# A change to a kernel

A Trainium2 kernel in raw Bass. Each change is traced through the code before it is run; then its result is given, and at the end why.

## The inputs

From the reference program:

~~~python
kernel_name = 'mk_adj_ffn_d2_adj_r2_089a06'
~~~

The reference program's inputs, by name, type and shape:

~~~text
x: float32 [128, 128, 128]
adj: float32 [128, 128]
L0_gnn_W: float32 [128, 128]
L0_gnn_a: float32 [256, 1]
L0_ffn_gate_w: float32 [128, 16]
L0_ffn_gate_b: float32 [16]
L0_ffn_w1: float32 [16, 128, 256]
L0_ffn_w2: float32 [16, 128, 256]
L0_ffn_w3: float32 [16, 256, 128]
L1_gnn_w1_loop: float32 [128, 128]
L1_gnn_w1_neigh: float32 [128, 128]
L1_gnn_b1: float32 [128]
L1_gnn_w2_loop: float32 [128, 128]
L1_gnn_w2_neigh: float32 [128, 128]
L1_gnn_b2: float32 [128]
L1_ffn_weight: float32 [1, 8, 128, 128]
L1_ffn_proj_w: float32 [8, 128]
L1_ffn_proj_b: float32 [8]
L1_ffn_scale: float32 [1, 1, 128]
~~~

## The kernel

This version passes the check below. Parts that the changes do not touch are left out, as marked.

~~~python
import concourse.bass as bass
from concourse import mybir
from contextlib import ExitStack
# ... lines 4 to 9 stand in the diff
ACT = mybir.ActivationFunctionType
AX = mybir.AxisListType
P = 128
BATCH = 128
G = 4
NG = BATCH // G
GW = G * P
TOKENS = BATCH * P
E0 = 16
HID = 256
MT = 2 * TOKENS // P + E0
E1 = 8
PAT = 1 << E1
# ... lines 23 to 28 stand in the diff
SLOPE = 0.2
MASKED = -1e30
def steps(eng, stages, groups, ring=4):
    last = max(lag for lag, _ in stages)
# ... lines 33 to 36 left out
        for lag, work in stages:
# ... lines 38 to 48 left out
def group(q, r, ring=4):
    return ring * q + r
def as3(ap, n=G):
    return ap.rearrange("p (g c) -> p g c", g=n)
CREDIT = 4
def wait_done(eng, sem, t):
    eng.wait_ge(sem, t + (1 + CREDIT))
def wait_free(eng, sem, t, ring):
    eng.wait_ge(sem, t + (1 + CREDIT - ring))
def wait_loaded(eng, sem, q, copies=1):
    eng.wait_ge(sem, (q + 1) * (16 * copies))
def wait_stored(eng, sem, q):
    eng.wait_ge(sem, (q + 1) * 16)
# ... lines 62 to 69 stand in the diff
        ins.then_inc(self.sem, 1)
        self.eng.wait_ge(self.sem, self.base + self.n)
def alone(eng, ticks):
    eng.sem_inc(ticks, 1)
# ... lines 74 to 80 stand in the diff
        wait_free(nc.vector, used, group(q, r), 1)
        alone(nc.vector, ticks)
        for j in range(G):
            last = nc.vector.bn_stats(st[:, j, :], src[:, r, j * P:(j + 1) * P])
        last.then_inc(done, 1)
    return work
def moments(nc, ticks, st, have, mv, done):
    def work(q, r):
        wait_done(nc.vector, have, group(q, r))
        alone(nc.vector, ticks)
        for j in range(G):
            last = nc.vector.bn_aggr(mv[:, r, j, :], st[:, j, :])
        last.then_inc(done, 1)
    return work
def build(nc, xt, adj, adjT, W, WT, a12, gate_w, w12, w3, w1l, w1n, w2l, w2n, b1, b2, rows, wgt, projT, out):
    ctx = ExitStack()
    scope = [ctx]
    taken = set()
    def sb(name, shape, dt=F32):
        name = f"{name}_{len(taken)}" if name in taken else name
        taken.add(name)
        return scope[-1].enter_context(nc.sbuf_tensor(name, shape, dt))
    stage_sems = []
    def sem(name):
        stage_sems.append(nc.alloc_semaphore(name=name))
        return stage_sems[-1]
    def end_stage():
        nc.clear_and_free_semaphores(stage_sems)
        stage_sems.clear()
        nc.all_engine_barrier()
    ticks = {}
    for name in ("pool", "vector", "scalar", "tensor", "sync"):
        ticks[name] = ctx.enter_context(nc.semaphore(f"{name}_ticks"))
    vt, pt = ticks["vector"], ticks["pool"]
    def sems(name, n=4):
        return [sem(f"{name}{i}") for i in range(n)]
    with ctx:
        x1_d = nc.dram_tensor("x1_d", [P, BATCH * P], F32, kind="Internal").ap()
# ... lines 119 to 134 stand in the diff
        zeros_bf = sb("zeros_bf", [P, P], BF16)
# ... lines 136 to 143 stand in the diff
        row_id = sb("row_id", [P, 1])
        mask = sb("mask", [P, P], BF16)
# ... lines 146 to 157 left out
        scale = rows_b[:, E0 + E1:]
# ... lines 159 to 163 left out
        b2_s = sb("b2_s", [1, P])
# ... lines 165 to 172 stand in the diff
        wsum_hi = sb("wsum_hi", [P, 16, P])
        s_ld, s_pc, s_vc, s_mm = sem("const_loaded"), sem("pool_consts"), sem("vector_consts"), sem("const_mm")
        loads = [(W_s, W), (WT_s, WT), (a12_s, a12), (adj_s, adj), (adjT_s, adjT), (gw_s, gate_w), (rows_s, rows),
# ... lines 176 to 181 stand in the diff
                for dst, src in loads:
                    sp.dma_start(dst[:, :], src).then_inc(s_ld, 16)
                sp.dma_start(wgt_s[:, :, :], wgt).then_inc(s_ld, 16)
            @block.gpsimd
            def _(pool):
# ... lines 187 to 189 left out
                pool.memset(not_before[:, :], 1.0)
                pool.memset(ones_row[:, :], 1.0)
                pool.memset(mhalf[:, :], -0.5)
# ... lines 193 to 200 stand in the diff
                pool.affine_select(out=before[:, :], in_=before[:, :], compare_op=ALU.is_ge, fill=1.0, base=0,
                                   pattern=[[-1, P]], channel_multiplier=1)
# ... lines 203 to 209 stand in the diff
                v = nc.vector
# ... lines 211 to 235 left out
            def _(pe):
                pe.wait_ge(s_ld, 16 * (len(loads) + 1))
                pe.wait_ge(s_pc, 2)
                nc.tensor.matmul(psum[0][:, 0:2], WT_s[:, :], a12_s[:, :], start=True, stop=True).then_inc(s_mm, 1)
                nc.tensor.matmul(psum[1][:, 0:E0 + E1 + P], ones_row[:, :], rows_s[:, :], start=True, stop=True).then_inc(s_mm, 1)
# ... lines 241 to 250 left out
        a_st, a_maxs2, a_maxs, a_leaky, a_inv, a_st2, a_top, a_idx, a_kept = [sem("a_" + n) for n in (
            "x_stats max_s2 max_s leaky_max inverse_sum x1_stats top_values top_experts top_kept").split()]
# ... lines 253 to 258 stand in the diff
        rmax, shift, rsum = sb("rmax", [P, 3, G]), sb("shift", [P, 4, 2, G]), sb("rsum", [P, 4, G])
        pos, neg = sb("pos", [P, 2, GW]), sb("neg", [P, 2, GW])
        att, attT = sb("att", [P, 2, GW]), sb("attT", [P, 2, GW])
# ... lines 262 to 265 left out
        with nc.Block() as block:
            @block.sync
            def _(sp):
# ... lines 269 to 345 left out
                def shifts(q, r):
                    t = group(q, r)
                    wait_done(dve, a_leaky, t)
                    wait_free(dve, a_exp, t, 4)
                    v.tensor_tensor(shift[:, r, 0, :], s1_of(r), rmax[:, 2, :], ALU.subtract)
                    v.scalar_tensor_tensor(shift[:, r, 1, :], s1_of(r), SLOPE, rmax[:, 2, :], ALU.mult, ALU.subtract).then_inc(a_max, 1)
# ... lines 352 to 518 left out
        oh = [sb(f"oh{k}", [P, E0, BATCH]) for k in range(2)]
        both, cum, rank = sb("both", [P, E0, BATCH]), sb("cum", [P, E0, BATCH]), sb("rank", [P, E0, BATCH])
        ends, tot, tot_bf = sb("ends", [P, E0 + 1]), sb("tot", [P, E0]), sb("tot_bf", [P, E0], BF16)
        need_i, need, last_tile, off = sb("need_i", [P, E0], I32), sb("need", [P, E0]), sb("last_tile", [P, E0]), sb("off", [P, E0])
        endcol, inside = sb("endcol", [E0, 1]), sb("inside", [E0, MT], BF16)
        slot_f = sb("slot_f", [P, BATCH, 2])
        lo_i, hi_i = sb("lo_i", [P, BATCH, 2], I32), sb("hi_i", [P, BATCH, 2], I32)
        lo, hi = sb("lo", [P, BATCH, 2]), sb("hi", [P, BATCH, 2])
        lo_row, lo_graph, hi_sign = sb("lo_row", [P, 4, 2, P], BF16), sb("lo_graph", [P, 4, 2, P], BF16), sb("hi_sign", [P, 4, 2, MT + 1], BF16)
# ... lines 528 to 535 stand in the diff
            def _(sp):
# ... lines 537 to 539 left out
                sp.wait_ge(r_z, 1)
                for i in range(ZC):
                    sp.dma_start(sorted_z[:, i, :], zeros[:, :]).then_inc(s_w, 16)
                sp.wait_ge(s_w, 16 * (2 + ZC))
            @block.gpsimd
            def _(pool):
                pool.memset(zeros[:, :], 0.0).then_inc(r_z, 1)
                pool.wait_ge(r_wh, 1)
                pool.tensor_tensor(w12_lo[:, :, :], w12_s[:, :, :], w12_hi[:, :, :].bitcast(F32), ALU.subtract).then_inc(r_wl, 1)
            @block.scalar
            def _(act):
# ... lines 551 to 654 left out
        ix = sb("ix", [P, 4, TE], I32)
        xg, yo = sb("xg", [P, 4, TE, P]), sb("yo", [P, 4, TE, P])
        xT_hi, xT_lo, m_xh = sb("xT_hi", [P, 4, TE, P], F32R), sb("xT_lo", [P, 4, TE, P], F32R), sem("m_xT_hi")
        gate, hid, hidT = sb("gate", [P, 4, TE, HID]), sb("hid", [P, 4, TE, HID]), sb("hidT", [P, 4, TE, HID])
        bx, bh, bt, by = [psum[0], psum[1]], [[psum[2], psum[3]], [psum[4], psum[5]]], psum[6], psum[7]
        with nc.Block() as block:
# ... lines 661 to 764 left out
            def _(sp):
# ... lines 766 to 772 left out
                steps(sp, [(0, store)], EG)
                for r in range(4):
                    sp.wait_ge(y_st[r], 16 * (EG // 4 + 1))
# ... lines 776 to 810 stand in the diff
                    alone(sp, ticks["sync"])
                    sp.dma_start(xa[:, r, :], x1_d[:, bass.ds(t * GW, GW)]).then_inc(c_x1[r], 16)
                def store_x(q, r):
                    t = group(q, r)
# ... lines 815 to 833 stand in the diff
                    alone(pool, pt)
                    pool.tensor_copy(ix8[:, r, :], slot[:, bass.ds(t * G, G), :].rearrange("p g k -> p (g k)")).then_inc(c_ix, 1)
                    wait_done(pool, c_ix, t)
                    alone(pool, pt)
# ... lines 838 to 849 stand in the diff
                def combine1(q, r):
# ... lines 851 to 869 stand in the diff
                        wait_done(dve, root_done, group(q, r))
                        v.reciprocal(ve_[:, r, :], ve_[:, r, :]).then_inc(done, 1)
                    return work
                def shifts(rstd_done, mv_, ve_, nb_, done):
                    def work(q, r):
                        wait_done(dve, rstd_done, group(q, r))
                        v.scalar_tensor_tensor(nb_[:, r, :], mv_[:, r, :, 0], -1.0, ve_[:, r, :], ALU.mult, ALU.mult).then_inc(done, 1)
                    return work
                def half(q, r):
# ... lines 879 to 882 left out
                def add_x3(q, r):
# ... lines 884 to 888 left out
                def biased(q, r):
# ... lines 890 to 892 left out
                def open_gates(q, r):
                    wait_done(dve, c_zb, group(q, r))
                    v.scalar_tensor_tensor(gbit[:, :, :], zb[:, :, :], 0.0, bits[:, :].unsqueeze(1).to_broadcast([P, G, E1]),
                                           ALU.is_gt, ALU.mult).then_inc(c_gbit, 1)
                def patterns(q, r):
                    t = group(q, r)
                    wait_done(dve, c_gbit, t)
                    v.tensor_reduce(pat[:, bass.ds(t * G, G)], gbit[:, :, :], AX.X, ALU.add).then_inc(c_pat, 1)
# ... lines 901 to 935 stand in the diff
                        t = group(q, r)
                        wait_done(act, have, t)
                        s_.activation(ve_[:, r, :], mv_[:, r, :, 1], ACT.Sqrt, bias=eps_s[:, :]).then_inc(done, 1)
                    return work
                def norm(q, r):
# ... lines 941 to 948 left out
                def copy_T(q, r):
# ... lines 950 to 958 left out
                def copy_z2(q, r):
# ... lines 960 to 963 left out
                def relu1(q, r):
# ... lines 965 to 967 left out
                    s_.activation(h1T[:, r % 2, :], bH1[:, :], ACT.Relu, bias=b1_s[:, :]).then_inc(c_h1T, 1)
                def relu2(q, r):
                    t = group(q, r)
                    wait_done(act, c_h2, t)
                    wait_free(act, c_x3r, t, 2)
                    s_.activation(rl[:, r % 2, :], bH2[:, :], ACT.Relu, scale=0.5).then_inc(c_rl, 1)
# ... lines 974 to 997 stand in the diff
                def tr(q, r):
                    t = group(q, r)
                    wait_done(pe, c_xn, t)
                    wait_free(pe, c_xnT, t, 1)
# ... lines 1002 to 1004 left out
                def first(q, r):
# ... lines 1006 to 1011 left out
                def neigh1(q, r):
# ... lines 1013 to 1026 left out
                def neigh2(q, r):
# ... lines 1028 to 1033 left out
                    mm(bH2[:, :], adjT_s[:, :], z2s[:, r % 2, :], start=False, stop=True).then_inc(c_h2, 1)
                def tr4(q, r):
                    t = group(q, r)
# ... lines 1037 to 1183 stand in the diff
        b_xT, b_y, b_yv, b_ya = [sem("b_" + n) for n in "xT y y_vector y_scalar".split()]
        scope.append(ExitStack())
        xsT, yb_s = sb("xsT", [P, 4, TG * P], BF16), sb("yb_s", [P, 4, TG, P], BF16)
# ... lines 1187 to 1192 left out
        with nc.Block() as block:
            @block.gpsimd
            def _(pool):
                for r in range(2):
                    pool.memset(spread[:, r, :, :], 0.0).then_inc(b_z, 1)
            @block.tensor
            def _(pe):
# ... lines 1200 to 1243 left out
            def _(sp):
                for r in range(4):
                    sp.sem_inc(b_st[r], 16)
                def load(q, r):
# ... lines 1248 to 1254 stand in the diff
                    wait_done(sp, b_ya, t)
                    alone(sp, ticks["sync"])
                    sp.dma_start(yb_d[bass.ds(t * (TG * P), TG * P), :].rearrange("(k p) o -> p k o", p=P),
# ... lines 1258 to 1273 left out
                def load(q, r):
                    t = group(q, r)
                    wait_free(sp, e_o, t, 4)
                    alone(sp, ticks["sync"])
                    sp.dma_start(xe[:, r, :], x2_d[:, bass.ds(t * GW, GW)]).then_inc(e_x[r], 16)
# ... lines 1279 to 1319 left out
def kernel(x, adj, L0_gnn_W, L0_gnn_a, L0_ffn_gate_w, L0_ffn_gate_b, L0_ffn_w1, L0_ffn_w2, L0_ffn_w3, L1_gnn_w1_loop,
# ... lines 1321 to 1343 left out
    for name, a in laid.items():
        a = _np.ascontiguousarray(a)
        arrays[f"in_{name}_dram"] = a
        args.append(nc.dram_tensor(f"in_{name}_dram", a.shape, _mybir.dt.from_np(a.dtype), kind="ExternalInput").ap())
    for i, (shape, dtype) in enumerate(_OUTS):
        dt = _mybir.dt.from_np(_np.dtype(dtype))
        args.append(nc.dram_tensor(f"out_{i}_dram", shape, dt, kind="ExternalOutput").ap())
# ... lines 1351 to 1353 left out
~~~

## The check

Each version is built for the chip and then run in the instruction-level simulator with its race detector on. The run must end, and the outputs must be finite and agree with the reference within bounds. A version can fail by a data race, a semaphore race, a deadlock, NaN or inf, wrong values, a read of memory that it has not written, or a refusal by the build. The simulator fills memory that was never written with NaN and refuses most reads of bytes that still belong to an earlier tile.

## Change 1, to the kernel above

~~~diff
--- before.py
+++ after.py
@@ -4,6 +4,7 @@
 F32 = mybir.dt.float32
 F32R = mybir.dt.float32r
 BF16 = mybir.dt.bfloat16
+F16 = mybir.dt.float16
 I32 = mybir.dt.int32
 U32 = mybir.dt.uint32
 ALU = mybir.AluOpType
@@ -23,6 +24,7 @@
 PB = 64
 PT = (TOKENS // PB + PAT) * PB // P
 NB = P // PB
+RW = P + 16
 TG = 8
 TE = 2
 EPS = 1e-5
@@ -62,8 +64,8 @@
 class Links:
     def __init__(self, eng, sem, per_group=0):
         self.eng, self.sem, self.per_group, self.base, self.n = eng, sem, per_group, 0, 0
-    def at(self, t):
-        self.base, self.n = t * self.per_group, 0
+    def at(self, t, n=0):
+        self.base, self.n = t * self.per_group, n
     def then(self, ins):
         self.n += 1
         assert not self.per_group or self.n <= self.per_group
@@ -74,7 +76,7 @@
 def load_indices(nc, row, limit):
     return nc.values_load_multi_w_load_instructions(
         row, engines=[mybir.EngineType.PE], min_val=0, max_val=limit - 1,
-        skip_runtime_bounds_check_because="the table counts ranges that ended, and a minimum caps it at limit - 1")[1]
+        skip_runtime_bounds_check_because="an expert is a count of ranges that ended under a minimum, a pattern is a sum of gate bits")[1]
 def stats_of(nc, ticks, src, have, st, used, done):
     def work(q, r):
         wait_done(nc.vector, have, group(q, r))
@@ -119,16 +121,16 @@
         x2_d = nc.dram_tensor("x2_d", [P, BATCH * P], F32, kind="Internal").ap()
         xn_d = nc.dram_tensor("xn_d", [TOKENS, P], F32, kind="Internal").ap()
         y_d = nc.dram_tensor("y_d", [MT * P, P], F32, kind="Internal").ap()
-        sx_d = nc.dram_tensor("sx_d", [TOKENS, P], BF16, kind="Internal").ap()
-        sorted_d = nc.dram_tensor("sorted_d", [PT * P, P], BF16, kind="Internal").ap()
+        sorted_d = nc.dram_tensor("sorted_d", [PT * P, RW], BF16, kind="Internal").ap()
         yb_d = nc.dram_tensor("yb_d", [PT * P, P], BF16, kind="Internal").ap()
         xt_v = xt.rearrange("n b f -> n (b f)")
         out_v = out.rearrange("n b f -> n (b f)")
         xn_v = xn_d.rearrange("(n b) f -> n (b f)", b=BATCH)
-        sx_v = sx_d.rearrange("(n b) f -> n (b f)", b=BATCH)
         psum = [ctx.enter_context(nc.psum_tensor(f"bank{i}", [P, 512], F32)) for i in range(8)]
         ident = sb("ident", [P, P])
         ident_bf = sb("ident_bf", [P, P], BF16)
+        ident_h = sb("ident_h", [P, P], F16)
+        step_h = sb("step_h", [P, 2 * G], F16)
         before = sb("before", [P, P], BF16)
         not_before = sb("not_before", [P, P], BF16)
         ones_bf = sb("ones_bf", [P, P], BF16)
@@ -136,8 +138,7 @@
         ones_row = sb("ones_row", [1, P])
         mhalf = sb("mhalf", [P, G])
         eps_s = sb("eps_s", [P, 1])
-        count_i = sb("count_i", [P, NB * PT], I32)
-        count = sb("count", [P, NB * PT])
+        count = sb("count", [P, MT + 1])
         count_bf = sb("count_bf", [P, 256], BF16)
         hi_zero = sb("hi_zero", [P, MT + 1], BF16)
         row_i = sb("row_i", [P, 1], I32)
@@ -165,8 +166,6 @@
         b2x = sb("b2x", [1, GW])
         projT_s = sb("projT_s", [P, E1])
         bits = sb("bits", [P, E1])
-        expert = sb("expert", [P, BATCH, 2])
-        top = sb("top", [P, BATCH, 2])
         share = sb("share", [P, BATCH, 2])
         slot = sb("slot", [P, BATCH, 2], I32)
         wsum_lo = sb("wsum_lo", [P, 16, P])
@@ -176,6 +175,7 @@
                  (w1l_s, w1l), (w1n_s, w1n), (w2l_s, w2l), (w2n_s, w2n), (b1_s, b1), (b2_s, b2), (projT_s, projT)]
         scope.append(ExitStack())
         wgt_s = sb("wgt_s", [P, E1, P])
+        count_i = sb("count_i", [P, MT + 1], I32)
         with nc.Block() as block:
             @block.sync
             def _(sp):
@@ -193,8 +193,13 @@
                 pool.memset(eps_s[:, :], EPS)
                 pool.memset(ident[:, :], 0.0)
                 pool.memset(ident_bf[:, :], 0.0)
+                pool.memset(ident_h[:, :], 0.0)
+                pool.memset(step_h[:, 0:G], 0.0)
+                pool.memset(step_h[:, G:2 * G], 1.0)
                 link.then(pool.memset(before[:, :], 0.0))
                 pool.affine_select(out=ident[:, :], in_=ident[:, :], compare_op=ALU.not_equal, fill=1.0, base=0,
+                                   pattern=[[-1, P]], channel_multiplier=1)
+                pool.affine_select(out=ident_h[:, :], in_=ident_h[:, :], compare_op=ALU.not_equal, fill=1.0, base=0,
                                    pattern=[[-1, P]], channel_multiplier=1)
                 pool.affine_select(out=ident_bf[:, :], in_=ident_bf[:, :], compare_op=ALU.not_equal, fill=1.0, base=0,
                                    pattern=[[-1, P]], channel_multiplier=1)
@@ -203,7 +208,7 @@
                 pool.affine_select(out=not_before[:, :], in_=not_before[:, :], compare_op=ALU.is_ge, fill=0.0, base=0,
                                    pattern=[[-1, P]], channel_multiplier=1)
                 pool.iota(row_i[:, :], pattern=[[0, 1]], base=0, channel_multiplier=P)
-                link.then(pool.iota(count_i[:, :], pattern=[[1, NB * PT]], base=0, channel_multiplier=0))
+                link.then(pool.iota(count_i[:, :], pattern=[[1, MT + 1]], base=0, channel_multiplier=0))
             @block.vector
             def _(dve):
                 link = Links(dve, s_vc)
@@ -253,6 +258,9 @@
         a_pa, a_pd = sem("a_link_rstd"), sem("a_link_rstd2")
         a_avu, a_lg = sem("a_av_used"), sem("a_logits")
         scope.append(ExitStack())
+        expert = sb("expert", [P, BATCH, 2])
+        top = sb("top", [P, BATCH, 2])
+        scope.append(ExitStack())
         xa, xd, xo = sb("xa", [P, 4, GW]), sb("xd", [P, 4, GW]), sb("xo", [P, 4, GW])
         stats, mv, ve = sb("stats", [P, G, 6]), sb("mv", [P, 4, G, 2]), sb("ve", [P, 4, G])
         xn, xnT, wh = sb("xn", [P, 2, GW]), sb("xnT", [P, 2, GW]), sb("wh", [P, 4, 2, 2 * (P + 2)])
@@ -528,8 +536,8 @@
         sums, twice = sb("sums", [P, MT + 1]), sb("twice", [P, MT])
         r_sign, r_hi = sem("route_sign"), sem("route_hi")
         pairs = psum[3][:, 0:MT + 1]
-        ZC = 16
-        zeros, r_z = sb("zeros", [P, PT * P // ZC], BF16), sem("zeros_set")
+        ZC = 32
+        zeros, r_z = sb("zeros", [P, PT * RW // ZC], BF16), sem("zeros_set")
         sorted_z = sorted_d.rearrange("(p z k) f -> p z (k f)", p=P, z=ZC)
         with nc.Block() as block:
             @block.sync
@@ -776,35 +784,56 @@
         end_stage()
         scope.pop().close()
         scope.pop().close()
-        c_x1, c_y, c_x3, c_sx = sems("c_x1"), sems("c_y"), sems("c_x3"), sems("c_sx")
+        scope.pop().close()
+        c_x1, c_y, c_x3 = sems("c_x1"), sems("c_y"), sems("c_x3")
         (c_ix, c_x2, c_p1, c_xn, c_tr, c_xnT, c_z, c_zs, c_h1, c_h1T, c_z2, c_z2s, c_h2, c_rl, c_xm, c_x3r, c_p2, c_xn4, c_sgn,
-         c_tr4, c_xn4T, c_gate, c_oh, c_cntA, c_cntB, c_rkA, c_rkB, c_cnt) = [sem("c_" + n) for n in (
+         c_tr4, c_xn4T, c_gate, c_oh, c_turn, c_ohT, c_cnt, c_need, c_base, c_cum, c_maps, c_look, c_same, c_rk, c_slot) = [
+             sem("c_" + n) for n in (
              "index x2 rstd xn transposed xnT z z_copied h1 h1T z2 z2_copied h2 relu xm x3 rstd3 xn3 sign transposed3 xn3T "
-             "gate onehot countA countB rankA rankB counts").split()]
+             "gate onehot onehot_turned onehotT counted new_blocks base blocks_summed maps looked_up same_pattern ranks slots").split()]
+        c_sc, c_out, c_link = sems("c_scatter"), sem("c_scattered"), sem("c_link")
+        c_wt, c_sign, c_bp = sem("c_weights_summed"), sem("c_signs"), sem("c_block_patterns")
         c_v0, c_nb, c_nb3, c_zb, c_t1, c_xs, c_st, c_x3s, c_st3, c_gbit, c_pat, c_root, c_root3 = [sem("c_" + n) for n in (
             "zeroed shift shift3 gate_biased x1_y1 x2_sum stats x3_sum stats3 gate_bits pattern root root3").split()]
         scope.append(ExitStack())
         pat = sb("pat", [P, BATCH])
-        rank1 = sb("rank1", [P, BATCH])
+        signs = sb("signs", [P, PAT, P], BF16)
+        PS = PAT // NG
+        slot1 = sb("slot1", [P, BATCH], I32)
+        block_pat = sb("block_pat", [1, NB * PT], I32)
         scope.append(ExitStack())
         ix8 = sb("ix8", [P, 4, G * 2], I32)
         xa, yg = sb("c_xa", [P, 4, GW]), sb("yg", [P, 4, G * 2, P])
-        t1, x2 = sb("t1", [P, GW]), sb("x2", [P, 4, GW])
+        x2 = sb("x2", [P, 4, GW])
         stats, mv, ve, nb = sb("stats", [P, G, 6]), sb("mv", [P, 4, G, 2]), sb("ve", [P, 4, G]), sb("nb", [P, 4, G])
         stats3, mv3, ve3, nb3 = sb("stats3", [P, G, 6]), sb("mv3", [P, 4, G, 2]), sb("ve3", [P, 4, G]), sb("nb3", [P, 4, G])
         xn, xnT, xm = sb("xn", [P, 4, GW]), sb("xnT", [P, 2, GW]), sb("xm", [P, 4, GW])
         zs, h1T, z2s, rl = sb("zs", [P, 2, GW]), sb("h1T", [P, 2, GW]), sb("z2s", [P, 2, GW]), sb("rl", [P, 2, GW])
-        x3, xn4, xn4T, sx = sb("x3", [P, 4, GW]), sb("xn4", [P, 2, GW]), sb("xn4T", [P, 2, GW]), sb("sx", [P, 4, GW], BF16)
+        x3, xn4, xn4T = sb("x3", [P, 4, GW]), sb("xn4", [P, 4, GW]), sb("xn4T", [P, 2, GW])
+        sx = sb("sx", [P, 4, G, RW // 2], I32)
         zb, gbit = sb("zb", [P, G, E1]), sb("gbit", [P, G, E1])
-        oh = sb("oh", [P, 4, G, PAT], BF16)
-        junk = sb("junk", [P, G, PAT], BF16)
+        oh, ohT = sb("oh", [P, 2, G, PAT], F16), sb("ohT", [P, 2, G, 2, P], F16)
+        junk = sb("junk", [P, G, P], BF16)
+        wt = sb("wt", [P, PS, P])
+        seen, upto, opened, blocks = sb("seen", [P, 2, 2]), sb("upto", [P, 2, 2], I32), sb("opened", [P, 2, 2]), sb("blocks", [P, 2, 1])
+        seen_i, base, new, new_end = sb("seen_i", [P, 2], I32), sb("base", [P, 2]), sb("new", [P, 2, 2], BF16), sb("new_end", [P, 2])
+        maps = sb("maps", [P, 2, 2, G, 3], F16)
+        inb, look, ahead, jump = sb("inb", [P, G]), sb("look", [P, G, 3]), sb("ahead", [P, G]), sb("jump", [P, G])
+        ix1 = sb("ix1", [P, 4, G], I32)
         bT, bZ, bH1, bZ2, bH2, bT4, bG, bR = psum
+        counted = bG[:, 64:64 + 2 * (G + 1)].rearrange("p (h c) -> p h c", h=2)
+        summed = bG[:, 96:99]
+        looked = bG[:, 128:128 + 3 * G].rearrange("p (g c) -> p g c", g=G)
+        bR_h = bR[:, :].bitcast(F16)
+        def capped(t):
+            return min(t, NG - 1) if isinstance(t, int) else t
+        def signs_of_x(r):
+            return sx[:, r, :, :].rearrange("p g c -> p (g c)").bitcast(BF16).rearrange("p (g c) -> p g c", g=G)[:, :, 0:P]
         with nc.Block() as block:
             @block.sync
             def _(sp):
                 for r in range(4):
                     sp.sem_inc(c_x3[r], 16)
-                    sp.sem_inc(c_sx[r], 16)
                 def load(q, r):
                     t = group(q, r)
                     wait_free(sp, c_x2, t, 4)
@@ -815,19 +844,17 @@
                     wait_done(sp, c_x3r, t)
                     alone(sp, ticks["sync"])
                     sp.dma_start(x2_d[:, bass.ds(t * GW, GW)], x3[:, r, :]).then_inc(c_x3[r], 16)
-                def store_s(q, r):
-                    t = group(q, r)
-                    wait_done(sp, c_sgn, t)
-                    alone(sp, ticks["sync"])
-                    sp.dma_start(sx_v[:, bass.ds(t * GW, GW)], sx[:, r, :]).then_inc(c_sx[r], 16)
-                steps(sp, [(0, load), (10, store_x), (12, store_s)], NG)
+                steps(sp, [(0, load), (10, store_x)], NG)
                 for r in range(4):
                     sp.wait_ge(c_x3[r], 16 * (NG // 4 + 1))
-                    sp.wait_ge(c_sx[r], 16 * (NG // 4 + 1))
+                first_rows = sorted_d.rearrange("(k b) c -> k b c", b=PB)[:, 0, P:P + 2].bitcast(I32)
+                wait_done(sp, c_out, NG - 1)
+                sp.dma_start(block_pat[:, :].unsqueeze(2), first_rows.rearrange("(o k) c -> o k c", o=1), allow_slow_non_contiguous=True).then_inc(c_bp, 16)
+                sp.wait_ge(c_bp, 16)
             @block.gpsimd
             def _(pool):
-                for s in (c_ix,):
-                    pool.sem_inc(s, CREDIT)
+                pool.sem_inc(c_ix, CREDIT)
+                pool.sem_inc(c_out, CREDIT)
                 def gather(q, r):
                     t = group(q, r)
                     wait_free(pool, c_x2, t, 4)
@@ -838,12 +865,23 @@
                     for c in range(2 * G):
                         pool.indirect_dma_start(yg[:, r, c, :], None, y_d,
                                                 bass.IndirectOffsetOnAxis(ap=ix8[:, r, c:c + 1], axis=0)).then_inc(c_y[r], 16)
-                steps(pool, [(0, gather)], NG)
+                def scatter(q, r):
+                    t = group(q, r)
+                    wait_done(pool, c_slot, t)
+                    wait_done(pool, c_sgn, t)
+                    alone(pool, pt)
+                    for j in range(G):
+                        pool.indirect_dma_start(sorted_d, bass.IndirectOffsetOnAxis(ap=ix1[:, r, j:j + 1], axis=0),
+                                                sx[:, r, j, :].bitcast(BF16), None).then_inc(c_sc[r], 16)
+                def scattered(q, r):
+                    pool.wait_ge(c_sc[r], (q + 1) * (16 * G))
+                    pool.sem_inc(c_out, 1)
+                steps(pool, [(17, scattered), (15, scatter), (0, gather)], NG)
             @block.vector
             def _(dve):
                 v = nc.vector
-                for s in (c_p1, c_p2, c_t1, c_xs, c_st, c_x2, c_xm, c_x3s, c_st3, c_x3r, c_zb, c_gbit, c_pat, c_oh, c_rkA, c_rkB,
-                          c_nb, c_nb3):
+                for s in (c_p1, c_p2, c_t1, c_xs, c_st, c_x2, c_xm, c_x3s, c_st3, c_x3r, c_zb, c_gbit, c_pat, c_oh,
+                          c_nb, c_nb3, c_need, c_base, c_maps, c_rk, c_slot, c_wt):
                     dve.sem_inc(s, CREDIT)
                 def cols(j):
                     return slice(j * P, (j + 1) * P)
@@ -851,19 +889,19 @@
                     t = group(q, r)
                     wait_loaded(dve, c_x1[r], q)
                     wait_loaded(dve, c_y[r], q, 2 * G)
+                    wait_free(dve, c_xm, t, 4)
                     alone(dve, vt)
                     for j in range(G):
-                        last = v.scalar_tensor_tensor(t1[:, cols(j)], yg[:, r, 2 * j, :], share[:, bass.ds(t * G + j, 1), 0],
+                        last = v.scalar_tensor_tensor(x2[:, r, cols(j)], yg[:, r, 2 * j, :], share[:, bass.ds(t * G + j, 1), 0],
                                                       xa[:, r, cols(j)], ALU.mult, ALU.add)
                     last.then_inc(c_t1, 1)
                 def combine2(q, r):
                     t = group(q, r)
                     wait_done(dve, c_t1, t)
-                    wait_free(dve, c_xm, t, 4)
                     alone(dve, vt)
                     for j in range(G):
                         last = v.scalar_tensor_tensor(x2[:, r, cols(j)], yg[:, r, 2 * j + 1, :], share[:, bass.ds(t * G + j, 1), 1],
-                                                      t1[:, cols(j)], ALU.mult, ALU.add)
+                                                      x2[:, r, cols(j)], ALU.mult, ALU.add)
                     last.then_inc(c_xs, 1)
                 def inverses(root_done, ve_, done):
                     def work(q, r):
@@ -901,35 +939,81 @@
                 def onehots(q, r):
                     t = group(q, r)
                     wait_done(dve, c_pat, t)
-                    wait_free(dve, c_cntA, t, 3)
+                    wait_free(dve, c_cnt, t, 2)
                     alone(dve, vt)
                     for j in range(G):
-                        last = v.tensor_scalar(oh[:, r, j, :], count_bf[:, :], pat[:, bass.ds(t * G + j, 1)], None, ALU.is_equal)
+                        last = v.tensor_scalar(oh[:, r % 2, j, :], count_bf[:, :], pat[:, bass.ds(t * G + j, 1)], None, ALU.is_equal)
                     last.then_inc(c_oh, 1)
-                def ranks(h, counted, done):
-                    def work(q, r):
-                        t = group(q, r)
-                        wait_done(dve, counted, t)
-                        alone(dve, vt)
-                        for j in range(2):
-                            g = t * G + 2 * h + j
-                            last = v.scalar_tensor_tensor(junk[:, 2 * h + j, :], count[:, 0:PAT], pat[:, bass.ds(g, 1)],
-                                                          bR[:, j * PAT:(j + 1) * PAT], ALU.is_equal, ALU.mult,
-                                                          accum_out=rank1[:, bass.ds(g, 1)])
-                        last.then_inc(done, 1)
-                    return work
-                v.memset(oh[:, 3, 2, :], 0.0).then_inc(c_v0, 1)
-                v.memset(oh[:, 3, 3, :], 0.0).then_inc(c_v0, 1)
-                steps(dve, [(13, ranks(0, c_cntA, c_rkA)), (8, add_x3), (4, half), (8, stats_of(nc, vt, x3, c_x3s, stats3, c_x3r, c_st3)),
-                            (12, biased), (9, inverses(c_root3, ve3, c_p2)), (1, combine1), (8, moments(nc, vt, stats3, c_st3, mv3, c_x3r)), (12, open_gates),
-                            (2, inverses(c_root, ve, c_p1)), (1, combine2),
-                            (12, patterns), (13, ranks(1, c_cntB, c_rkB)), (12, onehots),
+                link = Links(dve, c_link, 11)
+                def new_blocks(q, r):
+                    t = group(q, r)
+                    was, now = r % 2, (r + 1) % 2
+                    link.at(t)
+                    wait_done(dve, c_cnt, t)
+                    wait_free(dve, c_look, t, 2)
+                    link.then(v.tensor_tensor(seen[:, now, :], seen[:, was, :], counted[:, :, G], ALU.add))
+                    v.scalar_tensor_tensor(base[:, :], upto[:, was, :], -float(PB), seen[:, was, :], ALU.mult, ALU.add)
+                    link.then(v.tensor_scalar(seen_i[:, :], seen[:, now, :], float(PB), None, ALU.add))
+                    v.tensor_tensor(maps[:, was, :, :, 0], counted[:, :, 0:G], base[:, :].unsqueeze(2).to_broadcast([P, 2, G]), ALU.add).then_inc(c_base, 1)
+                    link.then(v.tensor_scalar(upto[:, now, :], seen_i[:, :], PB.bit_length() - 1, None, ALU.arith_shift_right))
+                    v.tensor_tensor(new[:, was, :], upto[:, now, :], upto[:, was, :], ALU.subtract).then_inc(c_need, 1)
+                def open_blocks(q, r):
+                    t = group(q, r)
+                    was, now = r % 2, (r + 1) % 2
+                    link.at(t, 3)
+                    wait_done(dve, c_need, t)
+                    wait_done(dve, c_cum, t)
+                    link.then(v.scalar_tensor_tensor(new_end[:, :], summed[:, 0:2], blocks[:, was, :], new[:, was, :], ALU.add, ALU.add))
+                    v.tensor_copy(maps[:, was, :, :, 1], opened[:, was, :].unsqueeze(2).to_broadcast([P, 2, G]))
+                    v.tensor_tensor(blocks[:, now, :], blocks[:, was, :], summed[:, 2:3], ALU.add)
+                    link.then(v.scalar_tensor_tensor(new_end[:, :], new[:, was, :], 0.0, new_end[:, :], ALU.is_gt, ALU.mult))
+                    v.tensor_tensor(opened[:, now, :], opened[:, was, :], new_end[:, :], ALU.max)
+                    v.tensor_scalar(maps[:, was, :, :, 2], summed[:, 0:2].unsqueeze(2).to_broadcast([P, 2, G]), blocks[:, was, :], None,
+                                    ALU.add).then_inc(c_maps, 1)
+                def ranks(q, r):
+                    t = group(q, r)
+                    wait_done(dve, c_same, t)
+                    for j in range(G):
+                        last = v.scalar_tensor_tensor(junk[:, j, :], bR[:, cols(j)], 1.0, not_before[:, :], ALU.mult, ALU.mult,
+                                                      accum_out=inb[:, j:j + 1])
+                    last.then_inc(c_rk, 1)
+                def slots(q, r):
+                    t = group(q, r)
+                    link.at(t, 5)
+                    wait_done(dve, c_rk, t)
+                    wait_done(dve, c_look, t)
+                    wait_free(dve, c_out, t, 4)
+                    link.then(v.tensor_copy(look[:, :, :], looked))
+                    link.then(v.tensor_tensor(ahead[:, :], look[:, :, 0], inb[:, :], ALU.add))
+                    link.then(v.tensor_tensor(jump[:, :], look[:, :, 2], look[:, :, 1], ALU.subtract))
+                    link.then(v.scalar_tensor_tensor(jump[:, :], ahead[:, :], 0.0, jump[:, :], ALU.is_ge, ALU.mult))
+                    link.then(v.tensor_tensor(jump[:, :], jump[:, :], look[:, :, 1], ALU.add))
+                    link.then(v.scalar_tensor_tensor(ix1[:, r, :], jump[:, :], float(PB), ahead[:, :], ALU.mult, ALU.add))
+                    alone(dve, vt)
+                    v.tensor_copy(sx[:, r, :, P // 2], pat[:, bass.ds(t * G, G)])
+                    v.tensor_copy(slot1[:, bass.ds(t * G, G)], ix1[:, r, :]).then_inc(c_slot, 1)
+                def sum_weights(q, r):
+                    t = group(q, r)
+                    wait_free(dve, c_sign, t, 1)
+                    alone(dve, vt)
+                    v.tensor_tensor(wt[:, :, :], wsum_lo[:, (r % 2) * PS:(r % 2 + 1) * PS, :],
+                                    wsum_hi[:, bass.ds(2 * q + r // 2, 1), :].to_broadcast([P, PS, P]), ALU.add).then_inc(c_wt, 1)
+                v.memset(sx[:, :, :, P // 2:], 0).then_inc(c_v0, 1)
+                v.memset(seen[:, 0, :], -1.0).then_inc(c_v0, 1)
+                v.memset(upto[:, 0, :], 0).then_inc(c_v0, 1)
+                v.memset(opened[:, 0, :], 0.0).then_inc(c_v0, 1)
+                v.memset(blocks[:, 0, :], 0.0).then_inc(c_v0, 1)
+                dve.wait_ge(c_v0, 5)
+                steps(dve, [(8, add_x3), (12, biased), (4, half), (14, open_blocks), (8, stats_of(nc, vt, x3, c_x3s, stats3, c_x3r, c_st3)),
+                            (14, ranks), (9, inverses(c_root3, ve3, c_p2)), (1, combine1), (12, open_gates),
+                            (8, moments(nc, vt, stats3, c_st3, mv3, c_x3r)), (14, slots),
+                            (2, inverses(c_root, ve, c_p1)), (1, combine2), (12, patterns), (12, onehots),
                             (1, stats_of(nc, vt, x2, c_xs, stats, c_x2, c_st)), (9, shifts(c_p2, mv3, ve3, nb3, c_nb3)),
-                            (2, shifts(c_p1, mv, ve, nb, c_nb)), (1, moments(nc, vt, stats, c_st, mv, c_x2))], NG)
+                            (2, shifts(c_p1, mv, ve, nb, c_nb)), (1, moments(nc, vt, stats, c_st, mv, c_x2)), (13, new_blocks), (0, sum_weights)], NG)
             @block.scalar
             def _(act):
                 s_ = nc.scalar
-                for s in (c_root, c_root3, c_xn, c_xnT, c_zs, c_z2s, c_h1T, c_rl, c_xn4, c_sgn, c_xn4T):
+                for s in (c_root, c_root3, c_xn, c_xnT, c_zs, c_z2s, c_h1T, c_rl, c_xn4, c_sgn, c_xn4T, c_ohT, c_sign):
                     act.sem_inc(s, CREDIT)
                 def roots(have, mv_, ve_, done):
                     def work(q, r):
@@ -974,24 +1058,37 @@
                 def norm4(q, r):
                     t = group(q, r)
                     wait_done(act, c_nb3, t)
-                    wait_free(act, c_tr4, t, 2)
+                    wait_free(act, c_tr4, t, 4)
+                    wait_free(act, c_sgn, t, 4)
                     for j in range(G):
                         c = slice(j * P, (j + 1) * P)
-                        last = s_.activation(xn4[:, r % 2, c], x3[:, r, c], ACT.Identity, bias=nb3[:, r, j:j + 1], scale=ve3[:, r, j:j + 1])
+                        last = s_.activation(xn4[:, r, c], x3[:, r, c], ACT.Identity, bias=nb3[:, r, j:j + 1], scale=ve3[:, r, j:j + 1])
                     last.then_inc(c_xn4, 1)
+                def sign4(q, r):
+                    t = group(q, r)
                     wait_done(act, c_xn4, t)
-                    wait_stored(act, c_sx[r], q)
-                    s_.activation(sx[:, r, :], xn4[:, r % 2, :], ACT.Sign).then_inc(c_sgn, 1)
+                    wait_free(act, c_out, t, 4)
+                    s_.activation(signs_of_x(r), as3(xn4[:, r, :]), ACT.Sign).then_inc(c_sgn, 1)
+                def onehotT(q, r):
+                    t = group(q, r)
+                    wait_done(act, c_turn, t)
+                    wait_free(act, c_look, t, 2)
+                    s_.activation(ohT[:, r % 2, :, :, :].rearrange("p g h c -> p (g h c)"), bR_h, ACT.Copy).then_inc(c_ohT, 1)
+                def sign_table(q, r):
+                    t = group(q, r)
+                    wait_done(act, c_wt, t)
+                    s_.activation(signs[:, bass.ds(t * PS, PS), :], wt[:, :, :], ACT.Sign).then_inc(c_sign, 1)
                 def copy_T4(q, r):
                     t = group(q, r)
                     wait_done(act, c_tr4, t)
                     wait_free(act, c_gate, t, 2)
                     s_.activation(xn4T[:, r % 2, :], bT4[:, :], ACT.Copy).then_inc(c_xn4T, 1)
-                steps(act, [(2, roots(c_x2, mv, ve, c_root)), (9, roots(c_x3r, mv3, ve3, c_root3)), (3, norm), (10, norm4), (7, relu2), (6, copy_z2), (5, relu1), (4, copy_z), (10, copy_T4), (3, copy_T)], NG)
+                steps(act, [(2, roots(c_x2, mv, ve, c_root)), (9, roots(c_x3r, mv3, ve3, c_root3)), (3, norm), (10, norm4), (7, relu2), (6, copy_z2), (13, sign4), (5, relu1), (4, copy_z), (13, onehotT),
+                            (10, copy_T4), (3, copy_T), (0, sign_table)], NG)
             @block.tensor
             def _(pe):
                 mm = nc.tensor.matmul
-                for s in (c_tr, c_z, c_h1, c_z2, c_h2, c_tr4, c_gate, c_cntA, c_cntB):
+                for s in (c_tr, c_z, c_h1, c_z2, c_h2, c_tr4, c_gate, c_turn, c_cnt, c_cum, c_look, c_same):
                     pe.sem_inc(s, CREDIT)
                 def cols(j):
                     return slice(j * P, (j + 1) * P)
@@ -1037,147 +1134,55 @@
                     wait_done(pe, c_xn4, t)
                     wait_free(pe, c_xn4T, t, 1)
                     for j in range(G):
-                        last = nc.tensor.transpose(bT4[:, cols(j)], xn4[:, r % 2, cols(j)], ident[:, :])
+                        last = nc.tensor.transpose(bT4[:, cols(j)], xn4[:, r, cols(j)], ident[:, :])
                     last.then_inc(c_tr4, 1)
                 def gates(q, r):
                     t = group(q, r)
                     wait_done(pe, c_xn4T, t)
                     wait_free(pe, c_zb, t, 1)
+                    wait_free(pe, c_base, t, 2)
                     for j in range(G):
                         last = mm(bG[:, j * E1:(j + 1) * E1], xn4T[:, r % 2, cols(j)], projT_s[:, :], start=True, stop=True)
                     last.then_inc(c_gate, 1)
-                def counts(r_was, h_was, r, h):
-                    a, b, c, d = oh[:, r_was, 2 * h_was, :], oh[:, r_was, 2 * h_was + 1, :], oh[:, r, 2 * h, :], oh[:, r, 2 * h + 1, :]
-                    for to, mine, whole, new in ((0, a, b, c), (1, b, c, d)):
-                        reg = bR[:, to * PAT:(to + 1) * PAT]
-                        mm(reg, not_before[:, :], mine, start=False, stop=False, skip_group_check=True)
-                        mm(reg, ones_bf[:, :], whole, start=False, stop=False, skip_group_check=True)
-                        last = mm(reg, before[:, :], new, start=False, stop=True, skip_group_check=True)
-                    return last
-                def countA(q, r):
+                def turn(q, r):
                     t = group(q, r)
                     wait_done(pe, c_oh, t)
-                    wait_free(pe, c_rkB, t, 1)
-                    counts((r + 3) % 4, 1, r, 0).then_inc(c_cntA, 1)
-                def countB(q, r):
-                    t = group(q, r)
-                    wait_done(pe, c_rkA, t)
-                    counts(r, 0, r, 1).then_inc(c_cntB, 1)
-                pe.wait_ge(c_v0, 2)
-                mm(bR[:, :], zeros_bf[:, :], oh[:, 3, 2:4, :], start=True, stop=True, skip_group_check=True)
-                steps(pe, [(13, countA), (7, neigh2), (6, second), (13, countB), (5, neigh1), (4, first), (10, tr4),
-                           (3, tr), (11, gates)], NG)
-                pe.wait_ge(c_rkB, NG + CREDIT)
-                mm(bR[:, 0:PAT], not_before[:, :], oh[:, 3, 2, :], start=False, stop=False, skip_group_check=True)
-                mm(bR[:, 0:PAT], ones_bf[:, :], oh[:, 3, 3, :], start=False, stop=True, skip_group_check=True).then_inc(c_cnt, 1)
-        end_stage()
-        scope.pop().close()
-        d_v, d_mm, d_last, d_in, d_out = [sem("d_" + n) for n in "link mm last_block inside scattered".split()]
-        d_at, d_ix, d_x = sem("d_slot_link"), sem("d_index"), sems("d_x")
-        d_sc = sems("d_scatter")
-        d_wt, d_sign = sem("d_weights_summed"), sem("d_signs")
-        signs = sb("signs", [P, PAT, P], BF16)
-        PS = PAT // NG
-        slot1 = sb("slot1", [P, BATCH], I32)
-        block_pat = sb("block_pat", [1, NB * PT], I32)
-        scope.append(ExitStack())
-        need_i, need, last_b = sb("need_i", [P, PAT], I32), sb("need", [P, PAT]), sb("last_b", [P, PAT])
-        start, endcol = sb("start", [P, PAT]), sb("endcol", [P, 2])
-        inside = sb("inside", [P, 2, NB * PT], BF16)
-        start_of, ix = sb("start_of", [P, 4, G]), sb("ix", [P, 4, G], I32)
-        xs = sb("xs", [P, 4, G, P], BF16)
-        junk = sb("junk", [P, 4, PAT], BF16)
-        wt = sb("wt", [P, 2, PS, P])
-        HB = NB * PT // 2
-        with nc.Block() as block:
-            @block.vector
-            def _(dve):
-                v = nc.vector
-                for s in (d_wt, d_ix):
-                    dve.sem_inc(s, CREDIT)
-                link, at = Links(dve, d_v), Links(dve, d_at, 1)
-                counted = psum[7][:, 0:PAT]
-                link.then(v.tensor_scalar(need[:, :], counted, float(PB - 1), None, ALU.add))
-                link.then(v.tensor_copy(need_i[:, :], need[:, :]))
-                link.then(v.tensor_scalar(need_i[:, :], need_i[:, :], PB.bit_length() - 1, None, ALU.arith_shift_right))
-                link.then(v.tensor_copy(need[:, :], need_i[:, :]))
-                v.tensor_tensor_scan(last_b[:, :], need[:, :], need[:, :], 0.0, ALU.add, ALU.max).then_inc(d_last, 1)
-                dve.wait_ge(d_last, 1)
-                link.then(v.tensor_tensor(start[:, :], last_b[:, :], need[:, :], ALU.subtract))
-                link.then(v.tensor_scalar(start[:, :], start[:, :], float(PB), None, ALU.mult))
-                dve.wait_ge(d_mm, 1)
-                for h in range(2):
-                    last = v.tensor_copy(endcol[:, h:h + 1], psum[0][:, h * P:h * P + 1])
-                link.then(last)
-                for h in range(2):
-                    last = v.tensor_scalar(inside[:, h, :], count[:, :], endcol[:, h:h + 1], None, ALU.is_ge)
-                last.then_inc(d_in, 1)
-                def slots(q, r):
-                    t = group(q, r)
-                    at.at(t)
-                    wait_free(dve, d_ix, t, 4)
-                    alone(dve, vt)
-                    for j in range(G):
-                        last = v.scalar_tensor_tensor(junk[:, j, :], count[:, 0:PAT], pat[:, bass.ds(t * G + j, 1)], start[:, :],
-                                                      ALU.is_equal, ALU.mult, accum_out=start_of[:, r, j:j + 1])
-                    at.then(last)
-                    wait_free(dve, d_out, t, 4)
-                    v.tensor_tensor(ix[:, r, :], start_of[:, r, :], rank1[:, bass.ds(t * G, G)], ALU.add).then_inc(d_ix, 1)
-                    wait_done(dve, d_ix, t)
-                    v.tensor_copy(slot1[:, bass.ds(t * G, G)], ix[:, r, :])
-                def sum_weights(q, r):
-                    t = group(q, r)
-                    wait_free(dve, d_sign, t, 2)
-                    alone(dve, vt)
-                    v.tensor_tensor(wt[:, r % 2, :, :], wsum_lo[:, (r % 2) * PS:(r % 2 + 1) * PS, :],
-                                    wsum_hi[:, bass.ds(2 * q + r // 2, 1), :].to_broadcast([P, PS, P]), ALU.add).then_inc(d_wt, 1)
-                steps(dve, [(0, slots), (0, sum_weights)], NG)
-                dve.wait_ge(d_mm, 2)
-                for h in range(2):
-                    last = v.tensor_scalar(block_pat[:, h * HB:(h + 1) * HB], psum[1 + h][0:1, 0:HB], float(PAT - 1), None, ALU.min)
-                link.then(last)
-            @block.scalar
-            def _(act):
-                act.sem_inc(d_sign, CREDIT)
-                def sign(q, r):
-                    t = group(q, r)
-                    wait_done(act, d_wt, t)
-                    nc.scalar.activation(signs[:, bass.ds(t * PS, PS), :], wt[:, r % 2, :, :], ACT.Sign).then_inc(d_sign, 1)
-                steps(act, [(0, sign)], NG)
-            @block.sync
-            def _(sp):
-                def load(q, r):
-                    t = group(q, r)
-                    wait_free(sp, d_out, t, 4)
-                    alone(sp, ticks["sync"])
-                    sp.dma_start(xs[:, r, :, :], sx_v[:, bass.ds(t * GW, GW)]).then_inc(d_x[r], 16)
-                steps(sp, [(0, load)], NG)
-            @block.gpsimd
-            def _(pool):
-                pool.sem_inc(d_out, CREDIT)
-                def scatter(q, r):
-                    wait_loaded(pool, d_x[r], q)
-                    wait_done(pool, d_ix, group(q, r))
-                    alone(pool, pt)
-                    for j in range(G):
-                        pool.indirect_dma_start(sorted_d, bass.IndirectOffsetOnAxis(ap=ix[:, r, j:j + 1], axis=0),
-                                                xs[:, r, j, :], None).then_inc(d_sc[r], 16)
-                def scattered(q, r):
-                    pool.wait_ge(d_sc[r], (q + 1) * (16 * G))
-                    pool.sem_inc(d_out, 1)
-                steps(pool, [(0, scatter), (2, scattered)], NG)
-            @block.tensor
-            def _(pe):
-                mm = nc.tensor.matmul
-                pe.wait_ge(d_last, 1)
-                for h in range(2):
-                    last = nc.tensor.transpose(psum[0][:, h * P:(h + 1) * P], last_b[:, h * P:(h + 1) * P], ident[:, :])
-                last.then_inc(d_mm, 1)
-                pe.wait_ge(d_in, 1)
-                for h in range(2):
-                    for k in range(2):
-                        last = mm(psum[1 + h][0:1, 0:HB], ones_bf[:, 0:1], inside[:, k, h * HB:(h + 1) * HB], start=k == 0, stop=k == 1)
-                last.then_inc(d_mm, 1)
+                    wait_free(pe, c_rk, t, 1)
+                    for j in range(G):
+                        for h in range(2):
+                            last = nc.tensor.transpose(bR_h[:, (2 * j + h) * P:(2 * j + h + 1) * P], oh[:, r % 2, j, h * P:(h + 1) * P], ident_h[:, :])
+                    last.then_inc(c_turn, 1)
+                    wait_free(pe, c_slot, t, 1)
+                    wait_done(pe, c_zb, capped(t + 1))
+                    for h in range(2):
+                        for j in range(G):
+                            last = mm(counted[:, h, :], oh[:, r % 2, j, h * P:(h + 1) * P], step_h[:, G - 1 - j:2 * G - j],
+                                      start=j == 0, stop=j == G - 1)
+                    last.then_inc(c_cnt, 1)
+                def sum_blocks(q, r):
+                    t = group(q, r)
+                    wait_done(pe, c_need, t)
+                    wait_done(pe, c_zb, capped(t + 2))
+                    mm(summed[:, 0:2], before[:, :], new[:, r % 2, :], start=True, stop=False)
+                    mm(summed[:, 1:2], ones_bf[:, :], new[:, r % 2, 0:1], start=False, stop=True)
+                    mm(summed[:, 2:3], ones_bf[:, :], new[:, r % 2, 0:1], start=True, stop=False)
+                    mm(summed[:, 2:3], ones_bf[:, :], new[:, r % 2, 1:2], start=False, stop=True).then_inc(c_cum, 1)
+                def same(q, r):
+                    t = group(q, r)
+                    wait_done(pe, c_ohT, t)
+                    for j in range(G):
+                        for h in range(2):
+                            last = mm(bR[:, cols(j)], ohT[:, r % 2, j, h, :], ohT[:, r % 2, j, h, :], start=h == 0, stop=h == 1)
+                    last.then_inc(c_same, 1)
+                def look_up(q, r):
+                    t = group(q, r)
+                    wait_done(pe, c_maps, t)
+                    for j in range(G):
+                        for h in range(2):
+                            last = mm(looked[:, j, :], ohT[:, r % 2, j, h, :], maps[:, r % 2, h, j, :], start=h == 0, stop=h == 1)
+                    last.then_inc(c_look, 1)
+                steps(pe, [(7, neigh2), (14, sum_blocks), (6, second), (14, same), (5, neigh1), (14, look_up), (4, first), (13, turn),
+                           (10, tr4), (3, tr), (11, gates)], NG)
         end_stage()
         scope.pop().close()
         b_in, b_st = sems("b_in"), sems("b_st")
@@ -1248,7 +1253,7 @@
                     t = group(q, r)
                     wait_free(sp, b_xT, t, 4)
                     alone(sp, ticks["sync"])
-                    sp.dma_start(xsT[:, r, :], sorted_d[bass.ds(t * (TG * P), TG * P), :], transpose=True).then_inc(b_in[r], 16)
+                    sp.dma_start(xsT[:, r, :], sorted_d[bass.ds(t * (TG * P), TG * P), 0:P], transpose=True).then_inc(b_in[r], 16)
                 def store(q, r):
                     t = group(q, r)
                     wait_done(sp, b_yv, t)
~~~

### Trace

1. The diff in order.
- F16 and `RW = P + 16 = 144`; `Links.at` takes a starting count.
- DRAM: `sx_d` goes and `sorted_d` rows widen to 144 bf16. New constants are `ident_h` and `step_h`. `count`/`count_i` become MT+1 = 273 wide, and `count_i` moves into the scope of `wgt_s`.
- `expert`/`top` move into their own scope, with a third pop before stage C. `ZC` is 32 and `zeros` is resized.
- Stage C: `signs`, `slot1`, `block_pat` and `wt` arrive, `t1` goes, and `xn4` has 4 slots. `sx` becomes I32 rows. Slots are computed online through bG and bR, and scatter moves into this stage.
- The old d stage is removed. The stage-b load takes columns 0:P.

2. Constants. `ident_h` and both halves of `step_h` are memset before `link.then(memset(before))`, whose wait precedes the `ident_h` select. All readers come later, past `all_engine_barrier`. Is `count` too short anywhere? The printed uses in stages C and d were 0:PAT and the 512-wide `inside`, which is removed. `hi_zero` and `pairs` are MT+1 wide, which fits 273. This closes on the printed lines.

3. Zero fill. PT = (16384/64 + 256)*64/128 = 256. `zeros` has 256*144/32 = 1152 columns; `(k f)` is 8*144 = 1152. The wait 16*(2+32) counts the new DMAs.

4. Scopes. `[ctx, expert, attention]` is followed by three pops before stage C. After stage C one pop removes the inner scope, leaving `pat`, `signs`, `slot1` and `block_pat` for stage b, as before. The pops between attention and routing are left out.

5. Space. `signs` (64 KiB) now coexists with the stage-C tiles. Those are about 8+16+8 for xa, yg, x2; 8+4+8 for xn, xnT, xm; 16 for zs to rl; 8+8+4 for x3, xn4, xn4T; 4.5 for sx; 8 for oh, ohT; 1+4 for junk, wt; 2 of small ones: near 108 KiB. With 67 KiB in the outer scope and roughly 30 KiB of persistent tiles this nears 205, against about 208 usable (the Trainium skill's SBUF page). Persistent declarations are left out, so the total cannot be formed. It remains a risk, not a finding.

6. Is the link counter consistent? `new_blocks` does 3 (seen, seen_i, upto), `open_blocks` 2 from 3, `slots` 6 from 5, so 11. DVE step s runs open(s-14), slots(s-14), new(s-13). For t=0 the counts are 3, 5, 11; then new(1) gives 14 = 11+3. At t=31 it ends at 352. It agrees.

7. Arithmetic. `seen` starts at -1. After 1 token seen=0, upto=64>>6=1; after 64, 127>>6=1; after 65, 2. `step_h[:, 3-j:8-j]` is five columns: j=0 gives 0,1,1,1,1; j=3 gives 0,0,0,0,1, so column c counts earlier j and column 4 is the total. `not_before[p,c]`=1 for c<=p, so `inb` is inclusive and the -1 makes it zero based. `before[k,m]`=1 for k<m, so `summed` is an exclusive prefix, with half 0 added for half 1. `ahead<0` uses `opened*64+ahead` (old block); otherwise `start*64+ahead`. A first token has ahead 0, the block's row 0. Values in `maps` are at most 512, exact in F16.

8. bG is shared by gates, counted, summed and looked. Can PE write it while DVE reads?
- `sum_blocks(s-14)`: waits `c_need` (counted read) and zb(s-12). slots(s-15) precedes new(s-14) on DVE.
- `look_up(s-14)`: waits `c_maps`, after the summed reads.
- `turn(s-13)`: waits slot(s-14), so looked is read, and zb(s-12).
- `gates(s-11)`: waits zb(s-12) and base(s-13). new(s-13) follows slots(s-14) on DVE.

Every writer is covered. At the tail `capped` gives 31; in the loop t+2 stays below NG.

9. PSUM bits. `start=True` clears the whole bank's bits, yet each earlier group is complete before the next start: h=0 before h=1, and columns 0:2 before column 2. `summed[:,1:2]` with start=False accumulates because the first matmul set column 1's bit. Does the unstopped column 0 matter? By the Trainium skill's PSUM page `last_mm` changes nothing. The group check is not shown.

10. bR. `turn(t)` writes eight f16 transposes, 8*128*2 = 2048 bytes, one bank, input, identity and output alike F16 and even runs. It waits rk(t-1). `onehotT` waits turn, `same` waits ohT, `ranks` waits same. One party touches the bank at a time. `ohT` slot reuse waits look(t-2), after same(t-2) in PE order; `oh` waits cnt(t-2), whose increment follows all its PE reads.

11. `maps`, `new`. `new_blocks` waits look(t-2) before rewriting slot `was`; sum_blocks(t-2) is earlier on PE. `base` is written, then a linked instruction completes before the read. `seen`, `upto`, `opened` and `blocks` at slot 0 are set before `wait_ge(c_v0, 5)`, with five increments.

12. `sx`. Its row has 72 words; signs fill words 0 to 63, pattern word 64, and memset covers 64 to 71. ACT and DVE both wait out(t-4); scatter waits both slot and sgn. `ix1` is rewritten only after out(t-4). The DMA reads no unwritten byte.

13. Deadlock? At step s=20: open(6) needs cum(6), which needs need(6) from step 19 and zb(8), which DVE runs second. look(6) needs maps(6) and ohT(6) from step 19. slots(6) needs look(6) and out(2), which Pool gives in step 19. turn(7) needs slot(6); onehotT(7) needs turn(7); sign4(7) needs out(3), Pool's first work of step 20, from scatter(3) in step 18. gates(9) needs base(7), after slots(6) on DVE. sum_weights(20) waits sign(19), from ACT step 19. No cycle appears. At the tail scattered(31) runs at step 48. `norm4` waits sgn(t-4), one step older. `add_x3`'s waits are left out.

14. Combine. `combine1` now writes `x2`, and the wait on xm(t-4) moved there with it. `combine2` waits `c_t1` and rewrites in place at equal addresses.

15. `wt` waits sign(t-1), signs waits wt(t). The hi index 2q+r//2 equals t//2 and low picks (r%2)*8: correct. The first `c_wt`/`c_sign` credits are listed.

16. `block_pat`. SP waits out(31); every scatter's 64 per slot group is counted before `c_out`. Block row 0, columns 128:130, is the pattern word; unused blocks read 0 from the fill. There are 512 short descriptors, well below the limit, and SP waits `c_bp`.

17. The stage-b transpose reads 2-byte rows with a 288-byte pitch from DRAM into an unchanged SBUF tile; the Trainium skill restricts dtype, partition multiple and SBUF alignment, all unchanged here.

18. Forecast: no ordering or value fault is found. The riskiest new access is the sharing of bG, closed by `wait_free(pe, c_base, t, 2)` with `wait_free(pe, c_slot, t, 1)`. The residual risk is the space total and the matmul group check.

Verdict before the run: it passes the check (chance of passing: 77 in 100).

### Result

The version passed the check. It also gave the right result on a Trainium2 chip.

## Why change 1 passed

A near version failed with a data race:

~~~text
RaceCondition: Single-core race (core 0)
WRITE(junk) without proper synchronization with prior op WRITE(junk) which is DVE instruction #2826, but this WRITE is only synchronized with DVE instructions through #2819.
Prior Instruction I-7115 : DVE TensorScalarPtr wait:S[c_same_pattern]>=5 out=[dt.bfloat16@junk_set:[[128, 128], [1, 128]], dt.float32@inb_set:[[4, 128], [1, 1]]] in=[dt.float32@bank7_set:[[512, 128], [1, 128]], 1, dt.bfloat16@not_before_set:[[128, 128], [1, 128]]] op0=AluOpType.mult reverse0=False op1=AluOpType.mult reverse1=False apply_transpose=False is_tensor_scalar_addr=False is_scalar_tensor_tensor=True is_tensor_tensor_scan=False negate_second_output=False 
[cut]
~~~

From that version to this one (the hunks that bear on the fault; 9 others are left out):

~~~diff
--- before.py
+++ after.py
@@ -812,5 +814,5 @@
         zb, gbit = sb("zb", [P, G, E1]), sb("gbit", [P, G, E1])
         oh, ohT = sb("oh", [P, 2, G, PAT], F16), sb("ohT", [P, 2, G, 2, P], F16)
-        junk = sb("junk", [P, P], BF16)
+        junk = sb("junk", [P, G, P], BF16)
         wt = sb("wt", [P, PS, P])
         seen, upto, opened, blocks = sb("seen", [P, 2, 2]), sb("upto", [P, 2, 2], I32), sb("opened", [P, 2, 2]), sb("blocks", [P, 2, 1])
@@ -971,5 +975,5 @@
                     wait_done(dve, c_same, t)
                     for j in range(G):
-                        last = v.scalar_tensor_tensor(junk[:, :], bR[:, cols(j)], 1.0, not_before[:, :], ALU.mult, ALU.mult,
+                        last = v.scalar_tensor_tensor(junk[:, j, :], bR[:, cols(j)], 1.0, not_before[:, :], ALU.mult, ALU.mult,
                                                       accum_out=inb[:, j:j + 1])
                     last.then_inc(c_rk, 1)
~~~

The near version broke in DVE scratch. `ranks` issues four `scalar_tensor_tensor` back to back, with no wait between them. The near version gave all four the output `junk[:, :]`. The message names that write as prior instruction #2826, carrying `S[c_same_pattern]>=5`. That is `ranks` at t=0, j=0, since `wait_done` waits for t+5. The later writer was synchronized only through #2819. It is likely the j=1 instruction, which the cut message does not print.

The deciding rule is the checker's, as the message states it: a second write to the same bytes needs synchronization with the first, even when both are DVE instructions. Here `junk` is `[P, G, P]` and each instruction writes `junk[:, j, :]`, so within a group the four outputs are disjoint, as are the `inb[:, j:j + 1]` columns.

Across groups the same slot is reused one step later. In between, `slots` runs `wait_done(dve, c_rk, t)` on the increment of the last `ranks` instruction, so DVE has waited for group t before group t+1 writes `junk` or `inb`. The reader of `inb`, the `ahead` instruction, is closed by its own `link.then`.

The trace in hindsight. The forecast was right. The bG and bR waits of steps 8 and 10 and the link counts of step 6 (3, 5, 11, then 14, ending at 352) recount correctly. No step checked the ordering of the writes of `junk` and `inb` in `ranks`: step 5 counted the size of `junk`, step 7 the value of `inb`, and step 10 followed the PSUM input only, so the risk that broke the near version was never closed. Step 5 guessed roughly 30 KiB of persistent tiles. Steps 4, 5 and 13 met left-out lines. The result settles the space total, the group check on `summed` and the `add_x3` waits for this version.

To carry over. When added vector instructions use a discarded output beside `accum_out`, check that scratch tile as a written operand: disjoint slices inside the loop, and a completion wait before the next group reuses them.
